# A change to a kernel

A Trainium2 kernel in raw Bass. Each change is traced through the code before it is run; then its result is given, and at the end why.

## The inputs

From the reference program:

~~~python
kernel_name = 'mk_sandwich_d1_jaxref_r8_877b7d'
~~~

The reference program's inputs, by name, type and shape:

~~~text
L0_attn_x: float32 [1, 2048, 128]
L0_attn_W0: float32 [128, 128]
L0_attn_Wkv: float32 [256, 128]
L0_attn_bkv: float32 [256]
L0_attn_eta: float32 []
L0_ffn_Wqkv: float32 [6, 128, 3072]
L0_ffn_q_scale: float32 [6, 64]
L0_ffn_k_scale: float32 [6, 64]
L0_ffn_Wo: float32 [6, 1024, 128]
L0_ffn_ln_g: float32 [6, 128]
L0_ffn_ln_b: float32 [6, 128]
L0_ffn_W1: float32 [6, 128, 682]
L0_ffn_b1: float32 [6, 682]
L0_ffn_W2: float32 [6, 341, 128]
L0_ffn_b2: float32 [6, 128]
~~~

## The kernel

This version passes the check below. Parts that the changes do not touch are left out, as marked.

~~~python
from contextlib import ExitStack
import concourse.bass as bass
from concourse import mybir
F32 = mybir.dt.float32
BF16 = mybir.dt.bfloat16
I32 = mybir.dt.int32
ALU = mybir.AluOpType
ACT = mybir.ActivationFunctionType
AX = mybir.AxisListType
P = 128
TOKENS = 2048
TILES = TOKENS // P
LAYERS = 6
QUAD = 4
GROUPS = TILES // QUAD
STEPS = LAYERS * TILES
LASTG = (LAYERS - 1) * GROUPS
ALLG = LAYERS * GROUPS
HEADS, HD, WIN = 16, 64, 32
NWIN = P // WIN
KEYS = 2 * WIN
PAIRS = HEADS // 2
HID = 341
HBLK = [(0, 128), (128, 128), (256, HID - 256)]
EPS = 1e-5
QK_SCALE = 8.0
LEVELS = 7
SEED = float(0x5F3759DF)
RA, RB, RC, RD, R4 = 0.4517456106905988, 1.5027395617164994, 2.121015328620893, 0.7667312148036857, 0.2740586127947685
ROUNDS = LEVELS - 1
BLK = P // 2
UNITS = [(0, 2), (2, 2), (4, 4), (8, 4), (12, 4)]
R_A = 4
WHOLE_P = []
WHOLE_H = []
NRING = 4
LOAD_M = 15
LOAD_W = 8
def group_at(s, lag):
    n = s - lag
    return n // QUAD if n >= 0 and n % QUAD == 0 and n // QUAD < ALLG else -1
def feed_at(s, lag, late):
    if s - STEPS in late:
        return ALLG - 2 + late.index(s - STEPS)
    i = group_at(s, lag)
    return i if i < ALLG - 2 else -1
def norm_at(s):
    bodies = [STEPS + n for n in (6, 7, 10, 14)]
    return LASTG + bodies.index(s) if s in bodies else -1
def chunk_at(s, j):
    return QUAD * (s + 1) + j if 0 <= s < GROUPS - 1 else -1
def unit_at(s, lag):
    u = s - lag + 2
    return u if 1 <= u < len(UNITS) else -1
def build(nc, x_d, wvT_d, w0T_d, bv_d, eta_d, wqk_d, scale_d, mvT_d, wo_d, w1_d, w2_d, par_d,
          ident_d, rep_d, mask_d, rope_d, kfac_d, level_d, out_d):
    ctx = ExitStack()
    with ctx:
        def sb(name, shape, dt=F32):
            return ctx.enter_context(nc.sbuf_tensor(name, shape, dt))
        def sem(name):
            return ctx.enter_context(nc.semaphore(name))
# ... lines 63 to 82 left out
        w2 = sb("w2", [P, 3, P])
        par = sb("par", [P, LAYERS, 8])
        tab = sb("tab", [P, 2, 4, HD])
        qa = sb("qa", [P, 2, 2048])
# ... lines 87 to 101 left out
        xf = sb("xf", [P, 2, QUAD, HD])
        xh = sb("xh", [P, 512])
        xnT = xh
        bst = sb("bst", [P, QUAD, 6])
        mv = sb("mv", [P, QUAD, 2])
# ... lines 107 to 122 left out
        def quads(t):
            return t.rearrange("p (g k n) -> p g k n", k=QUAD, n=P)
# ... lines 125 to 134 left out
        c_pT = [t.rearrange("p (k n) -> p k n", k=QUAD)
                for t in (xh[:, :], xf[:, :, :, :].rearrange("p a k n -> p (a k n)"),
                          x1_flat[:, half - 512:half], x1_flat[:, 2 * half - 512:2 * half])]
        mh_flat = mh[:, 1].rearrange("p g j n -> p (g j n)")
# ... lines 139 to 143 left out
        def c_u(c):
            return x0S[:, c * P + 1:c * P + 1 + P]
        psq = ctx.enter_context(nc.psum_tensor("psq", [P, 1024], F32))
        pss = ctx.enter_context(nc.psum_tensor("pss", [P, 1024], F32))
        ring = [ctx.enter_context(nc.psum_tensor(f"ring{i}", [P, 512], F32)) for i in range(NRING)]
        blocks = [t[:, 512 * i:512 * i + 512].rearrange("p (o k n) -> p o k n", o=2, k=QUAD) for t in (psq, pss) for i in range(2)]
        rblock = [t[:, 0:256].rearrange("p (k n) -> p k n", k=QUAD) for t in ring]
        BOTH = [slice(0, BLK), slice(BLK, P)]
        LO, HI = BOTH
# ... lines 153 to 167 left out
        filled = [sem(f"filled{b}") for b in range(NRING)]
        freed = [sem(f"freed{b}") for b in range(NRING)]
        pk_done, pq_done = sem("pk_done"), sem("pq_done")
        rope_k, rope_q, sum_k, sum_q = sem("rope_k"), sem("rope_q"), sem("sum_k"), sem("sum_q")
        sq_k, sq_q, ss_k, ss_q = sem("sq_k"), sem("sq_q"), sem("ss_k"), sem("ss_q")
        ssc_ready, seed_ready, rg_ready, rb_ready, rs_ready, rf_ready, rp_ready, rn_ready, qn_k, qn_q = (
# ... lines 174 to 176 left out
        tab_ready, kprev_ready = sem("tab_ready"), sem("kprev_ready")
# ... lines 178 to 181 left out
        bst_ready, mv_ready, vare_ready, rstd_ready = sem("bst_ready"), sem("mv_ready"), sem("vare_ready"), sem("rstd_ready")
        xh_ready, mrs_ready, nmr_ready = sem("xh_ready"), sem("mrs_ready"), sem("nmr_ready")
        f_stats, f_var, f_rstd, f_norm, f_out, s_out = (
            sem(n) for n in ("f_stats", "f_var", "f_rstd", "f_norm", "f_out", "s_out"))
        NCONST, NTABLES = 3, 6
        def wait(eng, s, value):
            if isinstance(value, int) and value <= 0:
                return
            eng.wait_ge(s, value)
        ring_uses = [0]
        place = {}
        def take(what, n):
            use = ring_uses[0]
            ring_uses[0] = use + 1
            place[what, n] = use % NRING, use // NRING
            return place[what, n]
        block = ctx.enter_context(nc.Block())
        @block.tensor
        def _(pe):
            mm, tr = nc.tensor.matmul, nc.tensor.transpose
            def project(t, n):
                tile, l = t % TILES, t // TILES
                if n in WHOLE_P:
                    return mm(psq[:, 512 * (n % 2):512 * (n % 2) + 512], x0S[:, tile * P:tile * P + P],
                              wqk[:, l % 2, 512 * n:512 * n + 512], start=True, stop=True)
                for w in range(NWIN):
                    last = mm(psq[WIN * w:WIN * w + WIN, 512 * (n % 2):512 * (n % 2) + 512],
                              x0S[:, tile * P + WIN * w:tile * P + WIN * w + WIN],
                              wqk[:, l % 2, 512 * n:512 * n + 512], start=True, stop=True)
                return last
            def halves_turned(banks, src, blocks=8):
                for blk in range(blocks):
                    for r in range(2):
                        rows = slice(64 * r, 64 * r + 64)
                        last = tr(banks[r][:, 64 * blk:64 * blk + 64], src(blk)[rows], ident[rows, rows])
                        if blk == blocks - 1:
                            last.then_inc(filled[ring.index(banks[r])], 1)
            def turn(banks, t, first):
                halves_turned(banks, lambda blk: qa[:, t % 2, (first + blk) * P:(first + blk) * P + P])
            def values(bank, t, w):
                tile, l = t % TILES, t // TILES
                for g in range(4):
                    last = mm(bank[WIN * g:WIN * g + WIN, :], x0S[:, tile * P + WIN * w:tile * P + WIN * w + WIN],
                              mh[:, l % 2, g, :, :].rearrange("p j n -> p (j n)"), start=True, stop=True)
                return last
            def mask(t):
                for g in range(4):
                    for r in range(2):
                        rows = slice(HD * r, HD * r + HD)
                        mm(pss[WIN * g:WIN * g + WIN, 512 * r:512 * r + 512], rep16[rows, WIN * g:WIN * g + WIN],
                           mask16[rows, int(t % TILES == 0), :], start=True, stop=True, skip_group_check=True)
            def scores(t, half):
                for w in range(NWIN):
                    for g in range(4):
                        for r in range(2):
                            rows, pair = slice(HD * r, HD * r + HD), 4 * half + g
                            col = 512 * r + 256 * half + KEYS * w
                            last = mm(pss[WIN * g:WIN * g + WIN, col:col + KEYS], qT[rows, pair, WIN * w:WIN * w + WIN],
                                      kT[rows, t % 2, pair, WIN * w:WIN * w + KEYS],
                                      start=False, stop=True, skip_group_check=True)
                return last
            def mix(bank, t, part):
                for b in (2 * part, 2 * part + 1):
                    for half in range(2):
                        for w in range(NWIN):
                            slot, v_w = (t % 2, w - 1 + half) if w + half > 0 else ((t + 1) % 2, NWIN - 1)
                            last = mm(bank[WIN * w:WIN * w + WIN, 0:P],
                                      pT[:, half, b * P + WIN * w:b * P + WIN * w + WIN],
                                      u4[:, slot, v_w, b * P:b * P + P],
                                      start=(b == 0 and half == 0), stop=(b == 3 and half == 1))
                return last
            def hidden(bank, k, gate):
                h0, n = HBLK[k]
                col = h0 + gate * HID
                if (k, gate) in WHOLE_H:
                    return mm(bank[0:n, :], w1[:, col:col + n], xnT[:, :], start=True, stop=True)
                for c in range(0, n, WIN):
                    m = min(WIN, n - c)
                    last = mm(bank[c:c + m, :], w1[:, col + c:col + c + m], xnT[:, :], start=True, stop=True)
                return last
            def narrow(bank):
                for k in range(QUAD):
                    for j, (h0, n) in enumerate(HBLK):
                        n += j == 2
                        for w in range(NWIN):
                            rows = slice(WIN * w, WIN * w + WIN)
                            last = mm(bank[rows, k * P:k * P + P], uT[0:n, j, k * P + WIN * w:k * P + WIN * w + WIN],
                                      w2[0:n, j, :], start=(j == 0), stop=(j == 2))
                return last
            def contract(i):
                bank, n = take("Z", i)
                if i % GROUPS == 0:
                    pe.wait_ge(w2_ready, 32 * (i // GROUPS + 1))
                abank, m = place["A2", i]
                pe.wait_ge(freed[abank], m + 1)
                wait(pe, freed[bank], n)
                narrow(ring[bank]).then_inc(filled[bank], 1)
            def merge(what, l):
                banks = [take("H%d" % j, l) for j in what]
                for bank, n in banks:
                    wait(pe, freed[bank], n)
                for k in range(4):
                    for j, (bank, n) in zip(what, banks):
                        rows = slice(HD * (j % 2), HD * (j % 2) + HD)
                        pair = 4 * (j // 2) + k
                        last = mm(ring[bank][:, k * P:k * P + P], mvT[rows, pair, :], wo[rows, pair, :], start=True, stop=True)
                        if k == 3:
                            last.then_inc(filled[bank], 1)
            def turn_in(g):
                pe.wait_ge(a_xn, g + 1)
                for k in range(QUAD):
                    last = tr(rbank[g][:, k, :], c_xn[:, g, k, :], ident[:, :])
                last.then_inc(a_tr, 1)
            def gram(g):
                pe.wait_ge(a_xT, g + 1)
                for k in range(QUAD):
                    for o in range(2):
                        for p in range(2):
                            last = mm(blocks[g][BOTH[p], o, k, :], c_xT[:, g, k, BOTH[p]], c_xT[:, g, k, BOTH[p ^ o]],
                                      start=True, stop=True)
                last.then_inc(a_gram, 1)
            def below(r, g):
                if r < ROUNDS - 1:
                    pe.wait_ge(a_b, 4 * r + g + 1)
                if r == 0:
                    pe.wait_ge(a_m0, 2 * g + 1)
                else:
                    pe.wait_ge(a_m, 4 * r - 4 + g + 1)
                if r == 1:
                    pe.wait_ge(a_v, g + 1)
                for k in range(QUAD):
                    if r < ROUNDS - 1:
                        for rows in BOTH:
                            last = mm(rblock[g][rows, k, :], c_b[r % 2][rows, g, k, :], c_mm[rows, g, 1, k, :], start=True, stop=True)
                    else:
                        last = mm(rblock[g][LO, k, :], c_g[HI, g, 1, k, :], c_inv[HI, g, k, HI], start=True, stop=True)
                last.then_inc(a_Q, 1)
            def update(r, g):
# ... lines 320 to 322 left out
                for k in range(QUAD):
                    if r < ROUNDS - 1:
                        for rows in BOTH:
                            mm(blocks[g][rows, 0, k, :], c_q[rows, g, k, :], c_mm[rows, g, 0, k, :], start=True, stop=True)
                        for rows in BOTH:
                            last = mm(blocks[g][rows, 1, k, :], c_mm[rows, g, 0, k, :], c_q[rows, g, k, :], start=True, stop=True)
                    else:
                        last = mm(blocks[g][LO, 1, k, :], c_mm[LO, g, 0, k, :], c_q[LO, g, k, :], start=True, stop=True)
                last.then_inc(a_U, 1)
            def targets(g):
                wait(pe, s_const, 16 * NCONST)
                for k in range(QUAD):
                    last = mm(rbank[g][:, k, :], c_xT[:, g, k, :], wvT, start=True, stop=True)
                last.then_inc(a_V, 1)
            def apply_x(g):
                bank, n = take("pT", g)
                pe.wait_ge(a_m, 4 * ROUNDS - 4 + g + 1)
                wait(pe, freed[bank], n)
                for k in range(QUAD):
                    last = mm(rbank[bank][:, k, :], c_xn[:, g, k, :], c_inv[:, g, k, :], start=True, stop=True)
                last.then_inc(filled[bank], 1)
            def apply_v(g):
                bank, n = take("qp", g)
                wait(pe, freed[bank], n)
                for k in range(QUAD):
                    last = mm(rbank[bank][:, k, :], c_inv[:, g, k, :], x0T[:, QUAD * g + k, :], start=True, stop=True)
                last.then_inc(filled[bank], 1)
            def chain_w(c):
                bank, n = take("cw", c)
                if c % QUAD == 0:
                    pbank, m = place["pT", c // QUAD]
                    pe.wait_ge(freed[pbank], m + 1)
                if c > 0:
                    dbank, m = place["cd", c - 1]
                    pe.wait_ge(freed[dbank], m + 1)
                wait(pe, freed[bank], n)
                mm(ring[bank][:, 0:P], c_pT[c // QUAD][:, c % QUAD, :], wT[:, :], start=True, stop=True).then_inc(filled[bank], 1)
            def chain_d(c):
                bank, n = take("cd", c)
                wbank, m = place["cw", c]
                pe.wait_ge(freed[wbank], m + 1)
                wait(pe, freed[bank], n)
                mm(ring[bank][:, 0:P], c_xn[:, c // QUAD, c % QUAD, :], c_u(c), start=True, stop=True).then_inc(filled[bank], 1)
            def features(u):
                bank, n = take("C", u)
                t0, size = UNITS[u]
                pe.wait_ge(l_done[1], u + 1)
                wait(pe, freed[bank], n)
                for k in range(size):
                    last = tr(ring[bank][:, k * P:k * P + P], x0T[:, t0 + k, :], ident[:, :])
                last.then_inc(filled[bank], 1)
# ... lines 374 to 424 left out
            for s in range(STEPS + 20):
                if chunk_at(s - 1, 1) >= 0:
                    chain_w(chunk_at(s - 1, 1))
                i = feed_at(s, 14, (5, 9))
                if i >= 0:
                    bank, n = take("G2", i)
                    wait(pe, freed[bank], n)
                    hidden(ring[bank], 2, 1).then_inc(filled[bank], 1)
                t = s - 5
                if 0 <= t < STEPS - 1:
                    bank, n = take("U3", t)
                    wait(pe, freed[bank], n)
                    values(ring[bank], t, 3).then_inc(filled[bank], 1)
                t = s - 4
                if 0 <= t < STEPS:
                    bank, n = take("U2", t)
                    wait(pe, freed[bank], n)
                    values(ring[bank], t, 2).then_inc(filled[bank], 1)
                if chunk_at(s - 1, 1) >= 0:
                    chain_d(chunk_at(s - 1, 1))
                t = s - 4
                if 0 <= t < STEPS:
                    scores(t, 1).then_inc(s_ready, 1)
                t = s - 3
                if 0 <= t < STEPS:
                    banks = [take("T2", t), take("T3", t)]
                    pe.wait_ge(qn_q, t + 1)
                    for bank, n in banks:
                        wait(pe, freed[bank], n)
                    turn([ring[bank] for bank, n in banks], t, 0)
                if chunk_at(s - 1, 2) >= 0:
                    chain_w(chunk_at(s - 1, 2))
                t = s - 1
                if 0 <= t < STEPS:
                    pe.wait_ge(sq_k, t + 1)
                    project(t, 0)
                    project(t, 1).then_inc(pq_done, 1)
                i = feed_at(s, 14, (5, 9))
                if i >= 0:
                    bank, n = take("A1", i)
                    wait(pe, freed[bank], n)
                    hidden(ring[bank], 1, 0).then_inc(filled[bank], 1)
                i = feed_at(s, 12, (3, 7))
                if i >= 0:
                    banks = [take("F0", i), take("F1", i)]
                    pe.wait_ge(xh_ready, i + 1)
                    for bank, n in banks:
                        wait(pe, freed[bank], n)
                    halves_turned([ring[bank] for bank, n in banks], lambda blk: xh[:, blk * P:blk * P + P], QUAD)
                t = s - 5
                if 0 <= t < STEPS:
                    bank, n = take("Y", t)
                    wait(pe, freed[bank], n)
                    pe.wait_ge(pt_ready, t + 1)
                    ubank, m = place["U3", t]
                    pe.wait_ge(freed[ubank], m + 1)
                    mix(ring[bank], t, 0)
                i = feed_at(s, 13, (3, 8))
                if i >= 0:
                    bank, n = take("G0", i)
                    for r in range(2):
                        nbank, m = place["F%d" % r, i]
                        pe.wait_ge(freed[nbank], m + 1)
                    if i % GROUPS == 0:
                        pe.wait_ge(w1_ready, 16 * (i // GROUPS + 1))
                    wait(pe, freed[bank], n)
                    hidden(ring[bank], 0, 1).then_inc(filled[bank], 1)
                if chunk_at(s - 1, 2) >= 0:
                    chain_d(chunk_at(s - 1, 2))
                if chunk_at(s - 1, 3) >= 0:
                    chain_w(chunk_at(s - 1, 3))
                u = unit_at(s, 3)
                if u >= 0:
                    features(u)
                t = s - 5
                if 0 <= t < STEPS:
                    bank, n = place["Y", t]
                    mix(ring[bank], t, 1).then_inc(filled[bank], 1)
                if s == STEPS + 3:
                    contract(ALLG - 3)
                    bank, n = take("U3", STEPS - 1)
                    wait(pe, freed[bank], n)
                    values(ring[bank], STEPS - 1, 3).then_inc(filled[bank], 1)
                if s == STEPS + 4:
                    bank, n = take("XS", ALLG - 1)
                    ybank, m = place["Y", STEPS - 1]
                    pe.wait_ge(freed[ybank], m + 1)
# ... lines 512 to 515 left out
                    mm(ring[bank][:, 0:QUAD * HD], ident_pad[:, P:2 * P],
                       x1[:, 1, first - 1:first - 1 + QUAD, :].rearrange("p k n -> p (k n)"), start=False, stop=True).then_inc(filled[bank], 1)
                i = feed_at(s, 13, (3, 8))
                if i >= 0:
                    bank, n = take("A0", i)
                    wait(pe, freed[bank], n)
                    hidden(ring[bank], 0, 0).then_inc(filled[bank], 1)
                t = s - 3
                if 0 <= t < STEPS:
                    bank, n = take("U0", t)
                    if t % TILES == 0:
                        for j in range(QUAD):
# ... lines 528 to 531 left out
                if chunk_at(s - 1, 3) >= 0:
                    chain_d(chunk_at(s - 1, 3))
                i = feed_at(s, 15, (6, 10))
                if i >= 0 and i != ALLG - 3:
                    contract(i)
                i = feed_at(s, 14, (5, 9))
                if i >= 0:
                    bank, n = take("A2", i)
                    wait(pe, freed[bank], n)
                    hidden(ring[bank], 2, 0).then_inc(filled[bank], 1)
                t = s - 3
                if 0 <= t < STEPS:
                    bank, n = take("U1", t)
                    wait(pe, freed[bank], n)
                    values(ring[bank], t, 1).then_inc(filled[bank], 1)
                if chunk_at(s, 0) >= 0:
                    chain_w(chunk_at(s, 0))
                i = group_at(s, 8)
                if 0 <= i < LASTG:
                    l, j = i // GROUPS + 1, i % GROUPS
                    if j % 2 == 0:
                        if j == 0:
                            pe.wait_ge(mw_ready, 32 * (l + 1))
                        merge((j, j + 1), l)
                i = feed_at(s, 13, (4, 8))
                if i >= 0:
                    bank, n = take("G1", i)
                    wait(pe, freed[bank], n)
                    hidden(ring[bank], 1, 1).then_inc(filled[bank], 1)
                t = s - 0
                if 0 <= t < STEPS:
                    if t < TILES:
                        for u in range(len(UNITS)):
                            if UNITS[u][0] == t:
                                cbank, m = place["C", u]
                                pe.wait_ge(freed[cbank], m + 1)
                    if t >= TILES and t % QUAD == 0:
                        for r in range(2):
                            xbank, m = place["X%d" % r, (t - TILES) // QUAD]
                            pe.wait_ge(freed[xbank], m + 1)
                    if t % TILES == 0:
                        pe.wait_ge(wqk_ready, 16 * (t // TILES + 1))
                    wait(pe, sq_q, t)
                    project(t, 2)
                    project(t, 3).then_inc(pk_done, 1)
                if chunk_at(s, 0) >= 0:
                    chain_d(chunk_at(s, 0))
                i = group_at(s, 15)
                if 0 <= i < LASTG:
                    banks = [take("X0", i), take("X1", i)]
                    zbank, m = place["Z", i]
                    pe.wait_ge(freed[zbank], m + 1)
                    for bank, n in banks:
                        wait(pe, freed[bank], n)
                    halves_turned([ring[bank] for bank, n in banks], lambda blk: x0T[:, QUAD * (i % GROUPS) + blk, :], QUAD)
                t = s - 2
                if 0 <= t < STEPS:
                    banks = [take("T0", t), take("T1", t)]
                    pe.wait_ge(qn_k, t + 1)
                    for bank, n in banks:
                        wait(pe, freed[bank], n)
                    turn([ring[bank] for bank, n in banks], t, 8)
                t = s - 3
                if 0 <= t < STEPS:
                    if t == 0:
                        mask(t)
                    wait(pe, mask_ready, t)
                    bank, n = place["T1", t]
                    pe.wait_ge(freed[bank], n + 1)
                    bank, n = place["T3", t]
                    pe.wait_ge(freed[bank], n + 1)
                    pe.wait_ge(kprev_ready, t + 1)
                    scores(t, 0)
        @block.vector
        def _(dve):
# ... lines 607 to 658 left out
            def corner(g):
                dve.wait_ge(a_U, 4 * ROUNDS - 4 + g + 1)
                v.tensor_scalar(c_inv[LO, g, :, HI], blocks[g][LO, 1], -1.0, None, ALU.mult).then_inc(a_m, 1)
            def chain_u(c):
                bank, n = place["cw", c]
                if c % QUAD == 0:
                    qbank, m = place["qp", c // QUAD]
                    dve.wait_ge(freed[qbank], m + 1)
                dve.wait_ge(filled[bank], n + 1)
                v.tensor_tensor(c_u(c), ring[bank][:, 0:P], c_u(c), ALU.subtract).then_inc(freed[bank], 1)
            def chain_W(c):
                bank, n = place["cd", c]
                dve.wait_ge(filled[bank], n + 1)
                v.scalar_tensor_tensor(wT[:, :], ring[bank][:, 0:P], coef[:, 1:2], wT[:, :], ALU.mult,
                                       ALU.add).then_inc(freed[bank], 1)
            def gate_first(i):
                bank, n = place["A0", i]
                dve.wait_ge(filled[bank], n + 1)
                gbank, m = place["G0", i]
                dve.wait_ge(freed[gbank], m + 1)
                rows = HBLK[0][1]
                v.scalar_tensor_tensor(uT[0:rows, 0, :], ring[bank][0:rows, :], par[0:rows, i // GROUPS, 2:3],
                                       uT[0:rows, 0, :], ALU.add, ALU.mult).then_inc(freed[bank], 1)
            def result(u):
# ... lines 683 to 711 left out
            def normal_first(j):
                t0, size = UNITS[0]
                dve.wait_ge(l_nmr[j], 1)
                for k in range(size):
                    last = v.tensor_scalar(x0T[:, t0 + k, :], (x0T, xmid)[j][:, t0 + k, :], lmv[:, j, k, 0:1], lrstd[:, j, k:k + 1],
                                           ALU.subtract, ALU.mult)
                last.then_inc(l_done[j], 1)
# ... lines 719 to 742 left out
            for s in range(STEPS + 20):
                if s in (STEPS + 4, STEPS + 8):
                    gate_first(ALLG - 2 + (s - STEPS - 4) // QUAD)
                u = unit_at(s, 2)
                if u >= 0:
# ... lines 748 to 756 left out
                if 0 <= t < STEPS:
                    dve.wait_ge(pq_done, t + 1)
                    dve.wait_ge(tab_ready, t + 1)
                    if t >= 2:
                        bank, n = place["T3", t - 2]
                        dve.wait_ge(filled[bank], n + 1)
                    v.tensor_tensor(a3[t % 2][:, 0:16, :], q3,
                                    tab[:, t % 2, 0, :].unsqueeze(1).broadcast_to([P, HEADS, HD]), ALU.mult)
                i = feed_at(s, 14, (6, 10))
                if i >= 0:
                    bank, n = place["A1", i]
# ... lines 768 to 770 left out
                    rows = HBLK[1][1]
                    v.scalar_tensor_tensor(uT[0:rows, 1, :], ring[bank][0:rows, :], par[0:rows, i // GROUPS, 3:4],
                                           uT[0:rows, 1, :], ALU.add, ALU.mult).then_inc(freed[bank], 1)
                if chunk_at(s - 1, 2) >= 0:
                    chain_W(chunk_at(s - 1, 2))
                t = s - 1
                if 0 <= t < STEPS:
                    wait(dve, sum_q, t)
                    v.tensor_tensor(b4[:, 0:16], q4[:, :, ::-1, :],
                                    tab[:, t % 2, 1, :].rearrange("p (a d) -> p a d", a=2).unsqueeze(1)
                                    .broadcast_to([P, HEADS, 2, HD // 2]), ALU.mult).then_inc(rope_q, 1)
                t = s - 5
                if 0 <= t < STEPS:
# ... lines 784 to 833 left out
                if chunk_at(s - 1, 3) >= 0:
                    chain_W(chunk_at(s - 1, 3))
                i = feed_at(s, 14, (6, 10))
                if i >= 0:
                    bank, n = place["A2", i]
# ... lines 839 to 841 left out
                    rows = HBLK[2][1]
                    v.scalar_tensor_tensor(uT[0:rows, 2, :], ring[bank][0:rows, :], par[0:rows, i // GROUPS, 4:5],
                                           uT[0:rows, 2, :], ALU.add, ALU.mult).then_inc(freed[bank], 1)
                u = unit_at(s, 1)
# ... lines 846 to 858 left out
                if chunk_at(s, 0) >= 0:
                    chain_u(chunk_at(s, 0))
                i = feed_at(s, 15, (6, 10))
                if i >= 0:
                    bank, n = place["Z", i]
# ... lines 864 to 877 left out
                if 0 <= t < STEPS:
                    dve.wait_ge(pk_done, t + 1)
                    dve.wait_ge(tab_ready, t + 1)
                    if t >= 2:
# ... lines 882 to 885 left out
                if chunk_at(s, 1) >= 0:
                    chain_u(chunk_at(s, 1))
                i = group_at(s, 9)
                if i >= 0:
                    dve.wait_ge(bst_ready, i + 1)
# ... lines 891 to 895 left out
                if 0 <= t < STEPS:
                    wait(dve, sum_k, t)
                    v.tensor_tensor(b4[:, 16:32], q4[:, :, ::-1, :],
                                    tab[:, t % 2, 3, :].rearrange("p (a d) -> p a d", a=2).unsqueeze(1)
                                    .broadcast_to([P, HEADS, 2, HD // 2]), ALU.mult).then_inc(rope_k, 1)
                t = s - 1
                if 0 <= t < STEPS:
# ... lines 903 to 921 left out
        def _(act):
            cp = nc.scalar.copy
            wait(act, s_cv, 1)
            nc.scalar.activation(nmr[:, :], eps[:, :], ACT.Identity)
            def normal(g):
                act.wait_ge(a_rs, R_A * (g + 1))
                for k in range(QUAD):
                    t = QUAD * g + k
                    last = nc.scalar.activation(c_xn[:, g, k, :], xmid[:, t, :], ACT.Identity, bias=anmr[:, t:t + 1],
                                                scale=arstd[:, t:t + 1])
                last.then_inc(a_xn, 1)
            def turned(g):
                act.wait_ge(a_tr, g + 1)
                cp(c_xT[:, g], rbank[g]).then_inc(a_xT, 1)
            def grammed(g):
                act.wait_ge(s_cv, 3)
                act.wait_ge(a_gram, g + 1)
                nc.scalar.activation(c_g[:, g], blocks[g], ACT.Copy, scale=coef[:, 0:1]).then_inc(a_g, 1)
            def merged(j):
                bank, n = place["H%d" % j, 0]
                act.wait_ge(filled[bank], n + 1)
                cp(mh[:, 0, :, 2 * (j % 2) + j // 2, :],
                   ring[bank][:, :].rearrange("p (k n) -> p k n", k=4)).then_inc(freed[bank], 1)
            def layer_norm(u, j):
                t0, size = UNITS[u]
                act.wait_ge(l_nmr[j], u + 1)
                for k in range(size):
                    last = nc.scalar.activation(x0T[:, t0 + k, :], (x0T, xmid)[j][:, t0 + k, :], ACT.Identity,
                                                bias=lnmr[:, j, k:k + 1], scale=lrstd[:, j, k:k + 1])
                last.then_inc(l_done[j], 1)
            def featured(u):
                t0, size = UNITS[u]
                bank, n = place["C", u]
                act.wait_ge(filled[bank], n + 1)
                cp(x0S[0:64, t0 * P:(t0 + size) * P], ring[bank][0:64, 0:size * P])
                cp(x0S[64:P, t0 * P + 1:(t0 + size) * P + 1], ring[bank][64:P, 0:size * P]).then_inc(freed[bank], 1)
# ... lines 958 to 969 left out
            for r in range(ROUNDS):
                for g in range(GROUPS):
                    act.wait_ge(a_Q, 4 * r + g + 1)
                    if r > 0:
                        act.wait_ge(a_U, 4 * r - 4 + g + 1)
                    rows = slice(0, P) if r < ROUNDS - 1 else LO
                    cp(c_q[rows, g], rblock[g][rows]).then_inc(a_q, 1)
                if r == 1:
# ... lines 978 to 980 left out
            def applied(g):
                bank, n = place["pT", g]
                act.wait_ge(filled[bank], n + 1)
                cp(c_pT[g], rbank[bank]).then_inc(freed[bank], 1)
                bank, n = place["qp", g]
                act.wait_ge(filled[bank], n + 1)
                cp(x0S[:, 512 * g + 1:512 * g + 513], ring[bank][:, :]).then_inc(freed[bank], 1)
# ... lines 988 to 999 left out
            for s in range(STEPS + 20):
                i = group_at(s, 8)
                if 0 <= i < LASTG:
                    l, first = i // GROUPS + 1, i % GROUPS
                    for j in ((first, first + 1) if first % 2 == 0 else ()):
                        bank, n = place["H%d" % j, l]
                        act.wait_ge(filled[bank], n + 1)
# ... lines 1007 to 1009 left out
                if 0 <= t < STEPS:
# ... lines 1011 to 1015 left out
                                   ring[bank][:, :].rearrange("p (k n) -> p k n", k=PAIRS)).then_inc(freed[bank], 1)
                    bank, n = place["T1", t]
                    act.wait_ge(filled[bank], n + 1)
                    wait(act, s_ready, t - 1)
                    wait(act, kprev_ready, t)
                    nc.scalar.copy(kT[:, t % 2, :, WIN + 64:WIN + 128],
                                   ring[bank][:, :].rearrange("p (k n) -> p k n", k=PAIRS)).then_inc(freed[bank], 1)
                i = feed_at(s, 13, (5, 8))
                if i >= 0:
                    bank, n = place["G2", i]
                    act.wait_ge(filled[bank], n + 1)
                    if i > 0:
                        zbank, m = place["Z", i - 1]
                        act.wait_ge(filled[zbank], m + 1)
                    rows = HBLK[2][1]
                    nc.scalar.activation(uT[0:rows, 2, :], ring[bank][0:rows, :], ACT.Gelu,
                                         bias=par[0:rows, i // GROUPS, 7:8]).then_inc(freed[bank], 1)
                t = s - 4
                if 0 <= t < STEPS - 1:
                    bank, n = place["U3", t]
                    act.wait_ge(filled[bank], n + 1)
                    if t >= 1:
                        ybank, m = place["Y", t - 1]
                        act.wait_ge(filled[ybank], m + 1)
                    nc.scalar.copy(u4[:, t % 2, 3, :], ring[bank][:, :]).then_inc(freed[bank], 1)
                u = unit_at(s, 1)
                if u >= 0:
                    layer_norm(u, 0)
                t = s - 0
                if 0 <= t < STEPS:
                    act.wait_ge(rope_k, t + 1)
                    wait(act, ss_k, t)
                    nc.scalar.activation(sq[:, 1, :], psq[:, :], ACT.Square).then_inc(sq_k, 1)
                t = s - 1
                if 0 <= t < STEPS:
                    act.wait_ge(ssc_ready, t + 1)
                    wait(act, rn_ready, t)
                    nc.scalar.activation(rg[:, :].bitcast(I32), ssc[:, :].bitcast(I32), ACT.Copy, bias=SEED,
                                         scale=-0.5).then_inc(seed_ready, 1)
                    act.wait_ge(seed_ready, t + 1)
                    wait(act, rb_ready, t)
                    nc.scalar.activation(ra[:, :], rg[:, :], ACT.Square).then_inc(rg_ready, 1)
                t = s - 3
                if 0 <= t < STEPS:
                    bank, n = place["U2", t]
                    act.wait_ge(filled[bank], n + 1)
                    if t >= 2:
                        ybank, m = place["Y", t - 2]
                        act.wait_ge(filled[ybank], m + 1)
                    nc.scalar.copy(u4[:, t % 2, 2, :], ring[bank][:, :]).then_inc(freed[bank], 1)
                t = s - 2
                if 0 <= t < STEPS:
                    bank, n = place["T2", t]
                    act.wait_ge(filled[bank], n + 1)
                    wait(act, s_ready, t)
                    nc.scalar.copy(qT[:, :, 0:64],
                                   ring[bank][:, :].rearrange("p (k n) -> p k n", k=PAIRS)).then_inc(freed[bank], 1)
                    bank, n = place["T3", t]
                    act.wait_ge(filled[bank], n + 1)
                    wait(act, s_ready, t)
                    nc.scalar.copy(qT[:, :, 64:128],
                                   ring[bank][:, :].rearrange("p (k n) -> p k n", k=PAIRS)).then_inc(freed[bank], 1)
                t = s - 1
                if 0 <= t < STEPS:
                    act.wait_ge(rb_ready, t + 1)
                    nc.scalar.activation(rs1[:, :], rb[:, :], ACT.Square, bias=rcon[:, 0:1]).then_inc(rs_ready, 1)
                    nc.scalar.activation(rs2[:, :], rb[:, :], ACT.Square, bias=rcon[:, 1:2]).then_inc(rs_ready, 1)
                    wait(act, rp_ready, t)
                    act.wait_ge(rs_ready, 2 * t + 1)
                    nc.scalar.activation(rf1[:, :], rs1[:, :], ACT.Copy, bias=RB)
                    act.wait_ge(rs_ready, 2 * t + 2)
                    nc.scalar.activation(rf2[:, :], rs2[:, :], ACT.Copy, bias=R4 * RD, scale=R4).then_inc(rf_ready, 1)
                i = feed_at(s, 11, (2, 6))
                if i >= 0:
                    l = i // GROUPS
                    bank, n = place["F1", i]
                    act.wait_ge(filled[bank], n + 1)
                    for r in (0, 1) if i >= ALLG - 2 else (0,):
                        bank, n = place["F%d" % r, i]
                        act.wait_ge(filled[bank], n + 1)
                        nc.scalar.activation(xnT[:, :].rearrange("p (k r n) -> p k r n", k=QUAD, r=2)[:, :, r, :],
                                             ring[bank][:, 0:QUAD * 64].rearrange("p (k n) -> p k n", k=QUAD), ACT.Identity,
                                             bias=par[:, l, 1:2], scale=par[:, l, 0:1]).then_inc(freed[bank], 1)
                t = s - 3
                if 0 <= t < STEPS:
                    act.wait_ge(p_shifted, t + 1)
                    nc.scalar.activation(pr[:, t % 2, :], pr[:, t % 2, :], ACT.Exp, scale=QK_SCALE).then_inc(exp_done, 1)
                if s == STEPS + 2:
                    t = STEPS - 1
                    bank, n = place["U3", t]
                    act.wait_ge(filled[bank], n + 1)
                    ybank, m = place["Y", t - 1]
                    act.wait_ge(filled[ybank], m + 1)
                    nc.scalar.copy(u4[:, t % 2, 3, :], ring[bank][:, :]).then_inc(freed[bank], 1)
                i = feed_at(s, 12, (2, 7))
                if i >= 0:
                    bank, n = place["G0", i]
                    act.wait_ge(filled[bank], n + 1)
                    if i > 0:
                        zbank, m = place["Z", i - 1]
                        act.wait_ge(filled[zbank], m + 1)
                    rows = HBLK[0][1]
                    nc.scalar.activation(uT[0:rows, 0, :], ring[bank][0:rows, :], ACT.Gelu,
                                         bias=par[0:rows, i // GROUPS, 5:6]).then_inc(freed[bank], 1)
                i = group_at(s, 11)
                if 0 <= i < ALLG - 2:
                    for r in (1,):
                        bank, n = place["F%d" % r, i]
                        act.wait_ge(filled[bank], n + 1)
                    l = i // GROUPS
                    nc.scalar.activation(xnT[:, :].rearrange("p (k r n) -> p k r n", k=QUAD, r=2)[:, :, 1, :],
                                         ring[bank][:, 0:QUAD * 64].rearrange("p (k n) -> p k n", k=QUAD), ACT.Identity, bias=par[:, l, 1:2],
                                         scale=par[:, l, 0:1]).then_inc(freed[bank], 1)
                t = s - 0
                if 0 <= t < STEPS:
                    act.wait_ge(rope_q, t + 1)
                    wait(act, ss_q, t)
                    nc.scalar.activation(sq[:, 0, :], psq[:, :], ACT.Square).then_inc(sq_q, 1)
                t = s - 3
                if 0 <= t < STEPS - 1:
                    act.wait_ge(p_shifted, t + 1)
                    nc.scalar.copy(pss[:, :].rearrange("p (r n) -> p r n", r=2),
                                   mask16[:, int((t + 1) % TILES == 0), :].unsqueeze(1).broadcast_to([P, 2, 512])).then_inc(mask_ready, 1)
                t = s - 2
                if 0 <= t < STEPS:
                    bank, n = place["U0", t]
                    act.wait_ge(filled[bank], n + 1)
                    if t >= 2:
                        ybank, m = place["Y", t - 2]
                        act.wait_ge(filled[ybank], m + 1)
                    nc.scalar.copy(u4[:, t % 2, 0, :], ring[bank][:, :]).then_inc(freed[bank], 1)
                u = unit_at(s, 2)
                if u >= 0:
                    featured(u)
                t = s - 2
                if 0 <= t < STEPS:
                    bank, n = place["U1", t]
                    act.wait_ge(filled[bank], n + 1)
                    if t >= 2:
                        ybank, m = place["Y", t - 2]
                        act.wait_ge(filled[ybank], m + 1)
                    nc.scalar.copy(u4[:, t % 2, 1, :], ring[bank][:, :]).then_inc(freed[bank], 1)
                if s == STEPS + 4:
                    bank, n = place["XS", ALLG - 1]
                    ybank, m = place["Y", STEPS - 1]
                    first = 1 + TILES - QUAD
# ... lines 1162 to 1164 left out
                    nc.scalar.copy(xf[:, 1], ring[bank][:, 0:QUAD * HD].rearrange("p (k n) -> p k n", k=QUAD)).then_inc(freed[bank], 1)
                i = group_at(s, 9)
                if i >= 0:
                    act.wait_ge(nmr_ready, i + 1)
# ... lines 1169 to 1171 left out
                    for k in range(QUAD):
                        last = nc.scalar.activation(xh[:, k * P:k * P + P].rearrange("p (a n) -> p a n", a=2), xf[:, :, k, :],
                                                    ACT.Identity, bias=nmr[:, k:k + 1], scale=rstd[:, k:k + 1])
                    last.then_inc(xh_ready, 1)
                i = feed_at(s, 12, (4, 7))
                if i >= 0:
                    bank, n = place["G1", i]
# ... lines 1179 to 1183 left out
                    nc.scalar.activation(uT[0:rows, 1, :], ring[bank][0:rows, :], ACT.Gelu,
                                         bias=par[0:rows, i // GROUPS, 6:7]).then_inc(freed[bank], 1)
                u = unit_at(s, 1)
                if u >= 0:
                    layer_norm(u, 1)
                t = s - 1
                if 0 <= t < STEPS:
# ... lines 1191 to 1194 left out
                    nc.scalar.activation(kT[:, t % 2, :, 0:WIN], kT[:, (t + 1) % 2, :, P:P + WIN],
                                         ACT.Copy, scale=kfac[:, 0:1]).then_inc(kprev_ready, 1)
                i = group_at(s, 14)
                if 0 <= i < LASTG:
                    bank, n = place["X0", i]
# ... lines 1200 to 1213 left out
        def _(pool):
# ... lines 1215 to 1217 left out
            def roots(mean_var, n, t_var, t_rstd, t_mrs, t_nmr, step, base):
                mean, var = (mean_var[:, :, k:k + 1].rearrange("p k o -> p (k o)") for k in range(2))
                g_.tensor_tensor(t_var, var, eps[:, 0:n], ALU.add).then_inc(step, 1)
                pool.wait_ge(step, base + 1)
                g_.tensor_tensor(t_rstd, t_var, neg_half[:, 0:n], ALU.pow).then_inc(step, 1)
                pool.wait_ge(step, base + 2)
                g_.tensor_tensor(t_mrs, mean, t_rstd, ALU.mult).then_inc(step, 1)
                pool.wait_ge(step, base + 3)
                return g_.tensor_scalar(t_nmr, t_mrs, -1.0, None, ALU.mult)
            def layer_norm(u, j):
                size = UNITS[u][1]
                pool.wait_ge(l_mv[j], u + 1)
                if u == 0:
                    var = lmv[:, j, 0:size, 1:2].rearrange("p k o -> p (k o)")
                    g_.tensor_tensor(lvare[:, j, 0:size], var, eps[:, 0:size], ALU.add).then_inc(l_rs[j], 1)
                    pool.wait_ge(l_rs[j], 1)
                    g_.tensor_tensor(lrstd[:, j, 0:size], lvare[:, j, 0:size], neg_half[:, 0:size], ALU.pow).then_inc(l_nmr[j], 1)
                    return
                wait(pool, l_done[j], u)
                roots(lmv[:, j, 0:size, :], size, lvare[:, j, 0:size], lrstd[:, j, 0:size], lmrs[:, j, 0:size],
                      lnmr[:, j, 0:size], l_rs[j], 3 * u - 2).then_inc(l_nmr[j], 1)
# ... lines 1239 to 1261 left out
            for s in range(0, STEPS + 20):
# ... lines 1263 to 1268 left out
                if 0 <= t < STEPS:
                    pool.wait_ge(rope_k, t + 1)
                    g_.tensor_tensor(qa[:, t % 2, 1024:2048], qa[:, t % 2, 1024:2048], qb[:, 1024:2048], ALU.add).then_inc(sum_k, 1)
                t = s - 3
# ... lines 1273 to 1281 left out
                if 0 <= t < STEPS:
                    wait(pool, rope_k, t - 1)
                    wait(pool, rope_q, t - 1)
                    g_.tensor_tensor(tab[:, t % 2, :, :].rearrange("p a d -> p (a d)"), rope[:, t % TILES, :],
                                     qk_scales[:, t // TILES, :], ALU.mult).then_inc(tab_ready, 1)
                t = s - 3
                if 0 <= t < STEPS:
                    pool.wait_ge(rn_ready, t + 1)
                    pool.wait_ge(sum_k, t + 1)
                    g_.tensor_tensor(a3[t % 2][:, 16:32, :], a3[t % 2][:, 16:32, :],
                                     rn[:, 16:32].unsqueeze(2).broadcast_to([P, HEADS, HD]), ALU.mult).then_inc(qn_k, 1)
                i = group_at(s, 20)
                if i >= LASTG:
                    g = i - LASTG
# ... lines 1296 to 1309 left out
                if 0 <= t < STEPS:
                    pool.wait_ge(rden_ready, t + 1)
                    g_.tensor_tensor(p4[t % 2], p4[t % 2], rden[:, :].unsqueeze(1).unsqueeze(3).broadcast_to([P, 2, HEADS, WIN]),
                                     ALU.mult).then_inc(p_ready, 1)
                i = group_at(s, 10)
                if i >= 0:
                    pool.wait_ge(mv_ready, i + 1)
# ... lines 1317 to 1319 left out
                    pool.wait_ge(vare_ready, i + 1)
                    wait(pool, xh_ready, i)
                    g_.tensor_tensor(rstd[:, :], vare[:, :], neg_half[:, :], ALU.pow).then_inc(rstd_ready, 1)
                    pool.wait_ge(rstd_ready, i + 1)
# ... lines 1324 to 1327 left out
                if 0 <= t < STEPS:
                    pool.wait_ge(rope_q, t + 1)
                    g_.tensor_tensor(qa[:, t % 2, 0:1024], qa[:, t % 2, 0:1024], qb[:, 0:1024], ALU.add).then_inc(sum_q, 1)
        @block.sync
        def _(sp):
            x_v = x_d.rearrange("(t p) d -> p t d", p=P)
            def load_x(g):
                sp.dma_start(xmid[:, QUAD * g:QUAD * g + QUAD, :], x_v[:, QUAD * g:QUAD * g + QUAD, :]).then_inc(a_x[g], 16)
# ... lines 1336 to 1344 left out
            for dst, src in ((kfac[:, :], kfac_d), (mask_in, mask_d), (rope[:, :, :], rope_d), (rep_in, rep_d),
                             (qk_scales[:, :, :], scale_d.partition_broadcast(P)), (par[:, :, :], par_d)):
                sp.dma_start(dst, src).then_inc(s_tables, 16)
            sp.dma_start(wqk[:, 0, :], wqk_d[0]).then_inc(wqk_ready, 16)
            def load_m(l):
                sp.dma_start(mvT[:, :, :], mvT_d[l]).then_inc(mw_ready, 16)
                sp.dma_start(wo[:, :, :], wo_d[l].rearrange("(a p) n -> p a n", p=P)).then_inc(mw_ready, 16)
            def load_w1(l):
                sp.dma_start(w1[:, :], w1_d[l]).then_inc(w1_ready, 16)
            def load_w2(l):
                sp.dma_start(w2[:, 0:2, :], w2_d[l, 0:256, :].rearrange("(a p) n -> p a n", p=P)).then_inc(w2_ready, 16)
                sp.dma_start(w2[0:HID + 1 - 256, 2, :], w2_d[l, 256:HID + 1, :]).then_inc(w2_ready, 16)
# ... lines 1357 to 1363 left out
            for s in range(STEPS + 20):
                i = group_at(s, 8)
                if 0 <= i < ALLG - 1:
                    g = i % GROUPS
                    bank, n = place["Y", QUAD * i + QUAD - 1]
                    sp.wait_ge(freed[bank], n + 1)
                    wait(sp, xh_ready, i)
                    tiles = slice(1 + QUAD * g, 1 + QUAD * g + QUAD)
                    sp.dma_start(xf[:, 0], x1[:, 0, tiles, :]).then_inc(xf_ready, 16)
# ... lines 1373 to 1379 left out
                if s % TILES == 0 and 1 <= l < LAYERS - 1:
                    sp.wait_ge(pq_done, TILES * l)
                    sp.dma_start(wqk[:, (l + 1) % 2, :], wqk_d[l + 1]).then_inc(wqk_ready, 16)
                if s % TILES == LOAD_M and l < LAYERS - 2:
# ... lines 1384 to 1399 left out
def constants():
# ... lines 1401 to 1415 left out
    scale = base[None, :] ** power
# ... lines 1417 to 1423 left out
    kfac = np.tile(np.concatenate([base, base]) ** (P // (WIN // 2)), 2).astype(np.float32)[:, None]
# ... lines 1425 to 1433 left out
def kernel(L0_attn_x, L0_attn_W0, L0_attn_Wkv, L0_attn_bkv, L0_attn_eta, L0_ffn_Wqkv, L0_ffn_q_scale,
# ... lines 1435 to 1443 left out
    par = np.zeros((LAYERS, P, 8), np.float32)
# ... lines 1445 to 1465 left out
    ins = [nc.dram_tensor(f"in_{n}", a.shape, F32, kind="ExternalInput").ap() for n, a in arrays.items()]
    out = nc.dram_tensor("out", (TOKENS, P), F32, kind="ExternalOutput").ap()
# ... lines 1468 to 1471 left out
~~~

## The check

Each version is built for the chip and then run in the instruction-level simulator with its race detector on. The run must end, and the outputs must be finite and agree with the reference within bounds. A version can fail by a data race, a semaphore race, a deadlock, NaN or inf, wrong values, a read of memory that it has not written, or a refusal by the build. The simulator fills memory that was never written with NaN and refuses most reads of bytes that still belong to an earlier tile.

## Change 1, to the kernel above

~~~diff
--- before.py
+++ after.py
@@ -457,6 +457,7 @@
                 t = s - 1
                 if 0 <= t < STEPS:
                     pe.wait_ge(sq_k, t + 1)
+                    pe.wait_ge(rope_k, t + 1)
                     project(t, 0)
                     project(t, 1).then_inc(pq_done, 1)
                 i = feed_at(s, 14, (5, 9))
@@ -572,6 +573,7 @@
                     if t % TILES == 0:
                         pe.wait_ge(wqk_ready, 16 * (t // TILES + 1))
                     wait(pe, sq_q, t)
+                    wait(pe, rope_q, t)
                     project(t, 2)
                     project(t, 3).then_inc(pk_done, 1)
                 if chunk_at(s, 0) >= 0:
@@ -1043,7 +1045,7 @@
                     layer_norm(u, 0)
                 t = s - 0
                 if 0 <= t < STEPS:
-                    act.wait_ge(rope_k, t + 1)
+                    act.wait_ge(pk_done, t + 1)
                     wait(act, ss_k, t)
                     nc.scalar.activation(sq[:, 1, :], psq[:, :], ACT.Square).then_inc(sq_k, 1)
                 t = s - 1
@@ -1128,7 +1130,7 @@
                                          scale=par[:, l, 0:1]).then_inc(freed[bank], 1)
                 t = s - 0
                 if 0 <= t < STEPS:
-                    act.wait_ge(rope_q, t + 1)
+                    act.wait_ge(pq_done, t + 1)
                     wait(act, ss_q, t)
                     nc.scalar.activation(sq[:, 0, :], psq[:, :], ACT.Square).then_inc(sq_q, 1)
                 t = s - 3
~~~

### Trace

1. The hunks:
 - PE, body `t = s - 1`: adds `pe.wait_ge(rope_k, t + 1)` before `project(t, 0)` and `project(t, 1)`, which write psq banks 0 and 1.
 - PE, body `t = s - 0`: adds `wait(pe, rope_q, t)` before `project(t, 2)` and `project(t, 3)`, on the same two banks.
 - ACT, K square: waits on `pk_done` instead of `rope_k`; reads `psq[:, :]`, writes `sq[:, 1, :]`, increments sq_k.
 - ACT, Q square: waits on `pq_done` instead of `rope_q`; reads `psq[:, :]`, writes `sq[:, 0, :]`, increments sq_q.
 No shape, tile or index changes.

2. First PE hunk: can the rope_k wait hang? For t=0, PE issues `project(0, 2)` and `project(0, 3).then_inc(pk_done, 1)` in body s=0, and needs rope_k >= 1 in body s=1. DVE raises rope_k after `dve.wait_ge(pk_done, t + 1)`, the tab_ready wait and `wait(dve, sum_k, t)`, which is skipped at t=0. The old code already made `sq_k` depend on rope_k through `act.wait_ge(rope_k, t + 1)`, so PE's sq_k wait implied the same condition. At t=50 the values are 51 and 51; at t=95 they are 96 and 96. No new cycle arises.

3. Second PE hunk: `wait(pe, rope_q, t)` at t=0 returns at once, since the value is 0. At t=1 it needs rope_q >= 1, raised by DVE for tile 0 in its body s=1. The old `wait(pe, sq_q, t)` implied it through `act.wait_ge(rope_q, t + 1)`. For t=95 it needs 95, raised by tile 94. This closes without a hang.

4. Do the two PE waits protect psq against overwriting? Before `project(t, 0)`, PE now waits for sq_k (ACT's read is over) and rope_k (DVE's read is over). Before `project(t, 2)` it waits for sq_q and rope_q. Both readers are covered, so no write to psq meets an old read.

5. ACT hunks, liveness and values: pk_done reaches t+1 before rope_k does, so the weaker wait cannot hang. The data is complete at that moment: pk_done sits on the last matmul of `project(t, 3)`, and the Trainium skill on TensorE says MATMULs complete in program order, so the `project(t, 2)` writes are complete too. Writes to `sq` remain behind `wait(act, ss_k, t)` and `wait(act, ss_q, t)`. Values would be right if reads did not disturb each other.

6. What does DVE do between pk_done and rope_k? For Q the printed lines are `dve.wait_ge(pq_done, t + 1)`, then `v.tensor_tensor(a3[t % 2][:, 0:16, :], q3, ...)`, then `v.tensor_tensor(b4[:, 0:16], q4[:, :, ::-1, :], ...).then_inc(rope_q, 1)`. K has the matching `b4[:, 16:32]` from `q4`, ending in rope_k. The definitions of q3 and q4 are left out. Still, the same q4 feeds both K and Q after the projections that write only psq, and `q3` is read under pq_done; both are views of psq, 16 heads of 64 columns, 1024 columns over both banks.

7. Is ACT's read now ordered against DVE's? For t=0, K: pk_done reaches 1. DVE is released and reads banks 0 and 1 on all 128 partitions, twice. ACT is released by the same value and runs `nc.scalar.activation(sq[:, 1, :], psq[:, :], ACT.Square)` over the same banks and partitions. The other ACT wait, ss_k, is 0 at t=0, and concerns the previous tile later. DVE waits for nothing from this ACT instruction before its rope reads: `wait(dve, sum_k, t)` is a previous-tile count. Nothing orders the two. Before the change, rope_k did, because it rises only after DVE's last psq read.

8. Are two reads harmless? The Trainium skill on PSUM says that ScalarE and VectorE accesses to one bank and quadrant at once raise PSUM_COLLISION, reads against reads included, and colliding readers mostly get wrong data. The footprints cover both banks and all four quadrants. The Q hunk has the same overlap under pq_done, for every tile.

9. Remaining places: the removed waits also gave ACT transitive knowledge of earlier DVE work. Printed later ACT writes keep their own waits, such as `p_shifted` before the pss copy and `rb_ready` before the rs squares. Semaphore increments still come from one engine each, so no wait gains a second source.

10. Weighing: liveness, overwriting and semaphores hold. The removed ACT-after-DVE order on psq is the fault: from the first tile, VectorE and ScalarE read the same two PSUM banks with nothing between them. The forecast is a PSUM bank conflict, reported as a data race, before any value is compared. The remaining doubt is whether the detector counts a pair of reads.

Verdict before the run: it fails with a data race (chance of passing: 17 in 100).

### Result

The version failed with a data race.

~~~text
PsumBankConflict: PSUM bank conflict (core 0): DVE READ(psq) and the earlier Activation READ(psq) both use PSUM bank 0, partitions 0-31, and nothing orders them: the earlier instruction is Activation instruction #68 and engine DVE is only synchronized with Activation instructions through #65.
Prior Instruction I-25743 : ACT Activation wait:S[pk_done]>=1 out=[dt.float32@sq_set+1024:[[2048, 128], [1, 1024]]] in=[dt.float32@psq_set:[[1024, 128], [1, 1024]], 0, 1, 0] func=ActivationFunctionType.Square  update:S[sq_k]++1
Current Instruction I-21129 : DVE TensorTensor wait:S[tab_ready]>=1 out=[dt.float32@qa_set+1024:[[4096, 128], [1, 1024]]] in=[dt.float32@psq_set:[[1024, 128], [1, 1024]], dt.float32@tab_set+128:[[512, 128], [0, 16], [1, 64]]] op=AluOpType.mult 
~~~

## Why change 1 failed

Another version passed the same check. Against the failing version (the hunks that bear on the fault; 5 others are left out):

~~~diff
--- before.py
+++ after.py
@@ -1045,7 +1048,7 @@
                     layer_norm(u, 0)
                 t = s - 0
                 if 0 <= t < STEPS:
-                    act.wait_ge(pk_done, t + 1)
+                    act.wait_ge(rope_k, t + 1)
                     wait(act, ss_k, t)
                     nc.scalar.activation(sq[:, 1, :], psq[:, :], ACT.Square).then_inc(sq_k, 1)
                 t = s - 1
@@ -1119,18 +1122,9 @@
                     rows = HBLK[0][1]
                     nc.scalar.activation(uT[0:rows, 0, :], ring[bank][0:rows, :], ACT.Gelu,
                                          bias=par[0:rows, i // GROUPS, 5:6]).then_inc(freed[bank], 1)
-                i = group_at(s, 11)
-                if 0 <= i < ALLG - 2:
-                    for r in (1,):
-                        bank, n = place["F%d" % r, i]
-                        act.wait_ge(filled[bank], n + 1)
-                    l = i // GROUPS
-                    nc.scalar.activation(xnT[:, :].rearrange("p (k r n) -> p k r n", k=QUAD, r=2)[:, :, 1, :],
-                                         ring[bank][:, 0:QUAD * 64].rearrange("p (k n) -> p k n", k=QUAD), ACT.Identity, bias=par[:, l, 1:2],
-                                         scale=par[:, l, 0:1]).then_inc(freed[bank], 1)
                 t = s - 0
                 if 0 <= t < STEPS:
-                    act.wait_ge(pq_done, t + 1)
+                    act.wait_ge(rope_q, t + 1)
                     wait(act, ss_q, t)
                     nc.scalar.activation(sq[:, 0, :], psq[:, :], ACT.Square).then_inc(sq_q, 1)
                 t = s - 3
~~~

The edit moved ACT's squares off `rope_k` and `rope_q`, DVE's last increments for psq, and onto `pk_done` and `pq_done`, PE's increments when psq is filled. For tile 0, `pk_done` reaching 1 releases ACT's read, and DVE's read as soon as `tab_ready` is 1 too. ACT's `nc.scalar.activation(sq[:, 1, :], psq[:, :], ACT.Square)` is I-25743. DVE's I-21129 also reads psq and writes qa from offset 1024. Both cover 1024 fp32 columns, two banks, on 128 partitions. Before this read DVE waits on nothing raised by that square; the message says it is synchronized with Activation only through #65, while the square is #68.

The deciding rule is on the skill's PSUM page and in the message: two engines on one bank and quadrant must be ordered, reads against reads included. PE's two added waits order PE's next write, and do not order these two reads.

The repair restores `act.wait_ge(rope_k, t + 1)` and `act.wait_ge(rope_q, t + 1)`. `rope_k` and `rope_q` are each raised by the later DVE multiply out of `q4`, so each square again follows DVE's reads. That is a cure, and the same order protected these squares in the original kernel. The Q pair has the same exposure; a report for it is not run.

A chip would be harmed when the reads overlap: the skill page measured PSUM_COLLISION for ScalarE-read with VectorE-read and mostly wrong data in the colliding readers.

The trace in hindsight. The forecast was right. Step 7 decided it: both engines wait for `pk_done` at 1 (DVE for `tab_ready` as well, which step 7 leaves out and which orders nothing here), with nothing from ACT's square reaching DVE before its read. Step 8 supplied the read-against-read rule.

Step 9 is false in "Semaphore increments still come from one engine each": `freed` is raised by DVE in `chain_u` and by ACT in `applied`. The change does not touch those increments, so the finding stands.

Step 6 inferred that q3 and q4 are views of psq from left-out definitions; the message confirms a psq operand for the K multiply it names. Step 10's doubt about two reads is settled: the detector counts them. The named pair is the K one at tile 0; the Q pair is likely but not run. No second fault was named.

To carry over. When a wait on one PSUM reader's finish is replaced by a wait on the producer's finish, check whether two engines can now read the same bank and quadrant together. On trn2 unordered reads of one bank and quadrant by ScalarE and VectorE can collide, even though neither writes PSUM.
